# A change to a kernel

A Trainium2 kernel in raw Bass. Each change is traced through the code before it is run; then its result is given, and at the end why.

## The inputs

From the reference program:

~~~python
kernel_name = 'mk_gnn_resnorm_d1_gnn_r8_2b60a8'
~~~

The reference program's inputs, by name, type and shape:

~~~text
x: float32 [1250, 512]
src: int32 [40000]
dst: int32 [40000]
edge_attr_3: float32 [40000, 3]
edge_weight: float32 [40000]
L0_gnn_W1: float32 [128, 128]
L0_gnn_b1: float32 [128]
L0_gnn_W2: float32 [20, 384]
L0_gnn_b2: float32 [384]
L0_gnn_W3: float32 [128, 384]
L0_gnn_b3: float32 [384]
L0_gnn_U: float32 [128, 128]
L0_gnn_V: float32 [128, 128]
L0_gnn_Wu1: float32 [256, 128]
L0_gnn_bu1: float32 [128]
L0_gnn_Wu2: float32 [128, 384]
L0_gnn_bu2: float32 [384]
~~~

## The kernel

This version passes the check below. Parts that the changes do not touch are left out, as marked.

~~~python
from contextlib import ExitStack
import concourse.bass as bass
from concourse import mybir
import numpy as np
F32 = mybir.dt.float32
BF16 = mybir.dt.bfloat16
I32 = mybir.dt.int32
U16 = mybir.dt.uint16
F16 = mybir.dt.float16
ALU = mybir.AluOpType
ACT = mybir.ActivationFunctionType
AX = mybir.AxisListType
P = 128
R_CUT = 1.4415
N_RBF = 20
EPS = 1e-5
MAGIC = 1.5 * 2.0 ** 23
TWO_ONES = float(np.array([0x3F803F80], np.uint32).view(np.float32)[0])
TWO_PI = float(np.nextafter(np.float32(2 * np.pi), np.float32(0)))
TJ = 4
GE = TJ * P
PARTS = 6
STACK = (0, 0, 0, 1, 1, 2)
STACK_W = (0, 1, 2, 0, 1, 0)
CHUNKS = 6
PIECES = 6
PB = 3
def build(nc, x, src, dst, ea, ew, W1, b1, W2, b2, W3, b3, U, V, Wu1, bu1, Wu2, bu2, out):
    N, D = x.shape
    E = src.shape[0]
    C = W1.shape[0]
    C3 = 3 * C
    TW = C3 + 2 * C
    NW = -(-N // P)
    NFULL = N // P
    NTAIL = N - NFULL * P
    NT = -(-E // P)
    NGF = E // GE
    ETAIL = E - NGF * GE
    GR = 81
    NPAD = NW * P
    RROWS = CHUNKS * N_RBF
    CH = GR * GE // CHUNKS
    PC = CH // PIECES
    PW = PC // PB
    GW = CHUNKS * CH
    NC1 = N + 1
    CB = NC1 // 3
# ... lines 49 to 51 left out
    node_table = nc.dram_tensor("node_table", (NPAD, TW), F32, kind="Internal").ap()
    rc_rows = nc.dram_tensor("rc_rows", (2, 3, GR * GE), BF16, kind="Internal").ap()
    part_rows = nc.dram_tensor("part_rows", (3, RROWS, CH), BF16, kind="Internal").ap()
    with ExitStack() as ctx:
        def sb(name, shape, dt=F32):
            return ctx.enter_context(nc.sbuf_tensor(name, shape, dt))
        def sem(name):
            return ctx.enter_context(nc.semaphore(name))
        psum = ctx.enter_context(nc.psum_tensor("psum", [P, 8, 512], F32))
        bank = [psum[:, i, :] for i in range(8)]
        class Region:
            def __init__(self, ap, width):
                self.ap, self.width, self.at = ap, width, 0
            def cut(self, width, dt=F32, rows=P):
                words = width if dt in (F32, I32) else -(-width // 2)
                a = self.ap[0:rows, self.at:self.at + words]
                self.at += words
                assert self.at <= self.width
                if dt in (BF16, F16, U16):
                    return a.bitcast(dt)[:, 0:width]
                return a if dt == F32 else a.bitcast(dt)
# ... lines 73 to 75 left out
        def regions():
            return (Region(radial[:, :].bitcast(F32), GW // 2), Region(work, NW * D + 2 * TJ * TW), Region(side, 9328))
        ident = sb("ident", [P, P])
        node_no = sb("node_no", [P, NPAD + 2], F16)
        ones_bf = sb("ones_bf", [3, P], BF16)
# ... lines 81 to 149 left out
        r_rad, r_work, r_side = regions()
        x1 = r_work.cut(NW * D).rearrange("p (w f) -> p w f", w=NW)
        rows = r_work.cut(2 * TJ * TW).rearrange("p (h j f) -> p h j f", h=2, j=TJ)
        cumul = r_side.cut(NW * (NC1 + 1), U16).rearrange("p (w f) -> p w f", w=NW)
        r_rad, r_work, r_side = regions()
        countsT = r_rad.cut(2 * NW * NPAD, BF16).rearrange("p (r s d) -> p r s d", r=2, s=NW)
        vuv = r_rad.cut(2 * NW * C3)
        vu = vuv.rearrange("p (w k f) -> p w k f", w=NW, k=2)[:, :, 0, :]
        vv = vuv.rearrange("p (w k f) -> p w k f", w=NW, k=2)[:, :, 1, :]
        update_parts = vuv.bitcast(BF16).rearrange("p (w k f) -> p w k f", w=NW, k=3)
        ident_bf = r_rad.cut(P, BF16)
# ... lines 161 to 164 left out
        r_work.cut(NW * D)
        x1T = r_work.cut(2 * D).rearrange("p (b f) -> p b f", b=2)
        sT1 = r_work.cut(NPAD)
        nrm = r_work.cut(NPAD).rearrange("p (w f) -> p w f", w=NW)
        nT = r_work.cut(NPAD)
        r_side.cut(NW * (NC1 + 1), U16)
        h1T = r_side.cut(NPAD)
        counts_b = r_side.cut(NPAD, BF16)
        rest_b = r_side.cut(NPAD, BF16)
        counts_f = h1T[:, 0:N]
        sq = r_side.cut(C3)
        stat = r_side.cut(NW * 12).rearrange("p (w f) -> p w f", w=NW)
        ssq = r_work.cut(2 * C).rearrange("p (b f) -> p b f", b=2)
        prod, dot = sq, ssq[:, 0, :]
        y = x1T
        hh = x1T[:, :, 0:C3]
        names = """ld_x ld_r ld_edges ld_w2 ld_weights pads_set pool_const picks_made dve_const half_pi_set dve_step cos_in
        cos_done rc_made r_split coef_split rc_stored turns_taken turn_made sin_done wave_scaled hi_made wave_less_hi mid_made lo_made
        parts_moved w2_split w2_moved edges_float edges_turned edges_taken span_made span_turned span_max span_row
        ranges_set s_turned s_taken z_made sig_made h_made filter_made filter_taken table_vec_made table_rest_made
        uv_turned uv_taken uv_made uv_set window_summed sums_flushed counts_flushed
        node_added x1T_turned x1T_taken v_made v_taken v_squared norm_sq norm_made norm_turned norm_taken s1_taken
        z1_made sig1_made h1_made gate_made gate_taken update_made counts_made counts_turned counts_copied counts_taken stage3_const most_made most_turned many_set rest_step rest_made rest_turned rest_taken update_hi update_less_hi update_mid update_split
        window_done res_made ln_stats ln_mean var_made std_made ln_scale y_made y_stored turn_read x_residual""".split()
        S = {n: sem(n) for n in names}
# ... lines 190 to 203 left out
        THIRDS = ((0, 512), (512, 1024), (1024, NPAD))
        EARLY = 3
        def out_bank(w):
            return 5 + w if w < EARLY else (w - EARLY) % 4
        def through(n, b):
            return (n + 1 - b) // 2
        def window_range(eng, w):
            first = eng.value_load(rng[0:1, bass.ds(w, 1)], min_val=0, max_val=NT - 1)
            end = eng.value_load(rng[0:1, bass.ds(w + W11, 1)], min_val=1, max_val=NT)
            return first, end
# ... lines 214 to 216 left out
            def load_rows(a, b_, width, done):
                sp.dma_start(a[0:NGF, :], b_[0:NGF * GE * width].rearrange("(g f) -> g f", f=GE * width)).then_inc(done, 16)
                sp.dma_start(a[NGF:NGF + 1, 0:ETAIL * width],
                             b_[NGF * GE * width:E * width].rearrange("(g f) -> g f", g=1)).then_inc(done, 16)
# ... lines 221 to 244 left out
            def load_stack(i):
                sp.wait_ge(parts_stored[i % 2], 16 * (i // 2 + 1))
                if i:
                    sp.wait_ge(S["parts_moved"], 16 * PARTS * i)
                else:
                    sp.wait_ge(S["pads_set"], 7)
                for q, k in enumerate(STACK):
                    sp.dma_start(radial[q * N_RBF:(q + 1) * N_RBF, :].rearrange("p (c f) -> p c f", c=CHUNKS)[:, :, i * PC:(i + 1) * PC],
                                 part_rows[k].rearrange("(n c) f -> n c f", c=CHUNKS)[:, :, i * PC:(i + 1) * PC]
                                 ).then_inc(S["parts_moved"], 16)
# ... lines 255 to 267 left out
        def _(pool):
# ... lines 269 to 284 left out
            g.iota(pick_i, pattern=[[0, N_RBF], [1, CHUNKS]], base=0, channel_multiplier=-1).then_inc(S["pool_const"], 1)
            g.memset(ident[:, :], 0.0).then_inc(S["pool_const"], 1)
            pool.wait_ge(S["pool_const"], 3)
            g.affine_select(out=ident[:, :], in_=ident[:, :], compare_op=ALU.not_equal, fill=1.0, base=0,
                            pattern=[[-1, P]], channel_multiplier=1).then_inc(S["pool_const"], 1)
            g.iota(tile_no_i[:, :], pattern=[[1, TJ]], base=0, channel_multiplier=TJ).then_inc(S["pool_const"], 1)
# ... lines 291 to 318 left out
            def gathers(t, h, q):
# ... lines 320 to 326 left out
                for j in (2 * q, 2 * q + 1):
# ... lines 328 to 330 left out
                    g.indirect_dma_start(
                        out=rows[:, h, j, :], out_offset=None, in_=node_table,
                        in_offset=bass.IndirectOffsetOnAxis(ap=idx[:, h, j:j + 1], axis=0)).then_inc(gathered[h][j], 16)
                pool.reg_add(slot_turns[h][q], slot_turns[h][q], 1)
                pool.reg_mov(slot_free[h][q], after[q])
                pool.reg_add(after[q], after[q], 1)
            def group_gathers(t, end, h):
                gathers(t, h, 0)
                with pool.If(t + 2 < end):
                    gathers(t, h, 1)
                pool.reg_mov(half, 1 - h)
# ... lines 342 to 351 left out
            pool.wait_ge(S["sums_flushed"], NW + 1)
            g.memset(counts_b[:, N:NPAD], 0.0).then_inc(S["stage3_const"], 1)
            g.memset(rest_b[:, N:NPAD], 0.0).then_inc(S["stage3_const"], 1)
            g.tensor_copy(ident_bf, ident[:, :]).then_inc(S["stage3_const"], 1)
            for w in range(NW):
                g.tensor_tensor(x1[:, w, :], x1[:, w, :], xw[:, w, :], ALU.add).then_inc(S["node_added"], 1)
                pool.wait_ge(S["node_added"], w + 1)
                g.tensor_tensor(xw[:, w, :], xw[:, w, :], x1[:, w, :], ALU.add).then_inc(S["x_residual"], 1)
            for w in range(NW):
                pool.wait_ge(S["update_hi"], w + 1)
                g.tensor_tensor(x1[:, w, :], x1[:, w, :], update_parts[:, w, 0, :], ALU.subtract).then_inc(S["update_less_hi"], 1)
                pool.wait_ge(S["update_mid"], w + 1)
                g.tensor_tensor(update_parts[:, w, 2, :], x1[:, w, :], update_parts[:, w, 1, :], ALU.subtract
                                ).then_inc(S["update_split"], 1)
        @block.scalar
        def _(act):
# ... lines 368 to 373 left out
            def load_piece(i, k):
                if i:
                    act.wait_ge(rc_spread[k], i)
                a.dma_start(rc_piece[:, k, :], rc_rows[k, :, 0:GW].rearrange("q (c f) -> (q c) f", c=CHUNKS)
                            [:, i * PC:(i + 1) * PC]).then_inc(rc_loaded[k], 16)
# ... lines 379 to 384 left out
            def take_filter(w):
                b = w % 2
                act.wait_ge(S["filter_made"], w + 1)
                if w >= 2:
                    act.wait_ge(table_stored[b], 16 * (w // 2))
                    act.wait_ge(S["table_vec_made"], w - 1)
                a.copy(first_filter[:, b, :], bank[6 + b][:, 0:C]).then_inc(S["filter_taken"], 1)
                a.copy(table_out[:, b, C3:TW], bank[6 + b][:, C:C3]).then_inc(S["table_rest_made"], 1)
            def store_table(w):
                act.wait_ge(S["table_vec_made"], w + 1)
                act.wait_ge(S["table_rest_made"], w + 1)
                a.dma_start(node_table[w * P:(w + 1) * P, :], table_out[:, w % 2, :]).then_inc(table_stored[w % 2], 16)
            def middle(i):
                act.wait_ge(S["wave_less_hi"], i + 1)
                a.copy(part[:, i % 2, 1, :], wave[:, i % 2, :]).then_inc(S["mid_made"], 1)
            for i in range(PIECES + 1):
                b = i % 2
# ... lines 402 to 414 left out
                if i:
                    act.wait_ge(S["wave_scaled"], i)
                    if i >= 3:
                        act.wait_ge(parts_stored[1 - b], 16 * ((i - 1) // 2))
                    a.copy(part[:, 1 - b, 0, :], wave[:, 1 - b, :]).then_inc(S["hi_made"], 1)
                    for w in (2 * i - 2, 2 * i - 1):
                        if w < NW:
                            take_filter(w)
                if i + 1 < PIECES:
                    load_piece(i + 1, 1)
            middle(PIECES - 1)
            pairs = act.alloc_register("signed_pair")
            turns = [act.alloc_register(f"widening_turn_of_pair{q}") for q in range(2)]
            for reg in [pairs] + turns:
                act.reg_mov(reg, 1)
            act.wait_ge(S["ranges_set"], 1)
            act.wait_ge(S["half_pi_set"], 2)
            act.wait_ge(S["edges_taken"], 6)
            def signs(t, q):
                m = act.snap(pairs)
                n = act.snap(turns[q])
                for j in (2 * q, 2 * q + 1):
                    act.wait_ge(sign_used[j % 2], m)
                    a.activation(sign[:, j % 2, 0:NC1], node_no[:, 1:1 + NC1], ACT.Sign,
                                 bias=src_b[:, bass.ds(t + j, 1)]).then_inc(sign_made[j % 2], 1)
                act.wait_ge(hot_made[q], n)
                a.copy(onehot[:, 2 * q:2 * q + 2, :], onehot_bf[:, 2 * q:2 * q + 2, :]).then_inc(hot_widened[q], 1)
                act.reg_add(pairs, pairs, 1)
                act.reg_add(turns[q], turns[q], 1)
            with act.Fori(0, NW) as w:
                first, end = window_range(act, w)
                with act.Fori(first, end, TJ) as t:
                    signs(t, 0)
                    with act.If(t + 2 < end):
                        signs(t, 1)
                act.wait_ge(S["lo_made"], PIECES)
                for b in range(2):
                    act.wait_ge(parts_stored[b], 16 * through(PIECES, b))
                counted = act.snap(pairs)
                for b in range(2):
                    act.wait_ge(sign_used[b], counted)
                a.activation(cumul[:, bass.ds(w, 1), 0:NC1].rearrange("p a (b f) -> p (a b) f", b=3), psum[:, 5:8, 0:CB],
                             ACT.Identity, bias=count_bias[:, :], scale=0.5).then_inc(S["counts_flushed"], 1)
                act.wait_ge(S["window_summed"], w + 1)
                a.copy(x1[:, bass.ds(w, 1), :], bank[4].unsqueeze(1)).then_inc(S["sums_flushed"], 1)
            for w in range(NW):
                b = w % 2
                act.wait_ge(S["x1T_turned"], w + 1)
                if w >= 2:
                    act.wait_ge(S["v_made"], w - 1)
                    act.wait_ge(S["s1_taken"], w - 1)
                a.copy(x1T[:, b, :], bank[b]).then_inc(S["x1T_taken"], 1)
                act.wait_ge(S["counts_turned"], 3 * w + 1)
                a.copy(countsT[:, 0, 0:4, w * P:(w + 1) * P], bank[6 + w % 2].rearrange("p (k f) -> p k f", f=P)
                       ).then_inc(S["counts_copied"], 1)
                act.wait_ge(S["v_made"], w + 1)
                a.copy(vu[:, w, :], bank[2 + b][:, 0:C3]).then_inc(S["v_taken"], 1)
                a.copy(vv[:, w, :], bank[4 + b][:, 0:C3]).then_inc(S["v_taken"], 1)
                if w:
                    act.wait_ge(S["norm_sq"], w)
                a.activation(sq[:, :], bank[4 + b][:, 0:C3], ACT.Square).then_inc(S["v_squared"], 1)
                if w:
                    act.wait_ge(S["norm_sq"], w)
                    a.activation(nrm[:, w - 1, :], ssq[:, (w - 1) % 2, :], ACT.Sqrt).then_inc(S["norm_made"], 1)
            act.wait_ge(S["norm_sq"], NW)
            a.activation(nrm[:, NW - 1, :], ssq[:, (NW - 1) % 2, :], ACT.Sqrt).then_inc(S["norm_made"], 1)
            for c, (lo, hi) in enumerate(THIRDS):
                act.wait_ge(S["z1_made"], c + 1)
                a.activation(h1T[:, lo:hi], bank[c][:, 0:hi - lo], ACT.Sigmoid, bias=bu1c[:, :]).then_inc(S["sig1_made"], 1)
            for w in range(NW + 2):
                if w < NW:
                    act.wait_ge(S["gate_made"], w + 1)
                    if w >= 2:
                        act.wait_ge(S["update_made"], 2 * (w - 1))
                    a.copy(hh[:, w % 2, :], bank[3 + w % 2][:, 0:C3]).then_inc(S["gate_taken"], 1)
                if 1 <= w <= NW:
                    act.wait_ge(S["update_made"], 2 * w)
                    a.copy(update_parts[:, w - 1, 0, :], x1[:, w - 1, :]).then_inc(S["update_hi"], 1)
                if w >= 2:
                    act.wait_ge(S["update_less_hi"], w - 1)
                    a.copy(update_parts[:, w - 2, 1, :], x1[:, w - 2, :]).then_inc(S["update_mid"], 1)
            for w in range(NW):
                act.wait_ge(S["var_made"], w + 1)
                a.activation(stat[:, w, 9:10], stat[:, w, 8:9], ACT.Sqrt).then_inc(S["std_made"], 1)
        @block.vector
        def _(dve):
            v = nc.vector
            steps = [0]
            def then(ins):
                steps[0] += 1
                ins.then_inc(S["dve_step"], 1)
                dve.wait_ge(S["dve_step"], steps[0])
            v.memset(half_pi[:, :], float(np.pi / 2)).then_inc(S["half_pi_set"], 1)
            v.memset(count_bias[:, :], E / 2 + 0.25).then_inc(S["half_pi_set"], 1)
            v.memset(ones_bf[:, :], 1.0).then_inc(S["dve_const"], 1)
            v.memset(zeros_bf[:, :], 0.0).then_inc(S["dve_const"], 1)
            dve.wait_ge(S["ld_r"], 32)
            v.tensor_scalar(tmp_a, r_r, R_CUT, None, ALU.min).then_inc(S["cos_in"], 1)
            then(v.reciprocal(coef, r_r))
            dve.wait_ge(S["cos_done"], 1)
            k = 0.5 * float(np.sqrt(np.float32(2.0 / R_CUT)))
            then(v.tensor_scalar(tmp_b, tmp_b, 1.0, k, ALU.add, ALU.mult))
            then(v.scalar_tensor_tensor(out=tmp_b, in0=r_r, scalar=R_CUT, in1=tmp_b, op0=ALU.is_lt, op1=ALU.mult))
            v.tensor_tensor(coef, tmp_b, coef, ALU.mult).then_inc(S["rc_made"], 1)
# ... lines 519 to 529 left out
            dve.wait_ge(S["pool_const"], 7)
            then(v.tensor_scalar(pick_f, pick_i, 0.0, None, ALU.is_equal))
            then(v.scalar_tensor_tensor(out=pick_f, in0=pick_i, scalar=-float(CHUNKS), in1=pick_f, op0=ALU.is_equal, op1=ALU.add))
            v.scalar_tensor_tensor(out=pick[:, :, :], in0=pick_i, scalar=-2.0 * CHUNKS, in1=pick_f,
                                   op0=ALU.is_equal, op1=ALU.add).then_inc(S["picks_made"], 1)
            then(v.tensor_scalar(harmonic[:, :], row_i, -(CHUNKS - 1) / 2, 1.0 / CHUNKS, ALU.add, ALU.mult))
            then(v.tensor_scalar(harmonic[:, :], harmonic[:, :], MAGIC, MAGIC, ALU.add, ALU.subtract))
            v.tensor_scalar(harmonic[:, :], harmonic[:, :], 1.0, 1.0 / (2 * R_CUT), ALU.add, ALU.mult).then_inc(S["picks_made"], 1)
            v.tensor_copy(node_no[:, :], node_no_i).then_inc(S["dve_const"], 1)
            dve.wait_ge(S["ld_edges"], 16 * 8)
# ... lines 540 to 545 left out
            then(v.tensor_copy(win_lo[:, :], win_lo_i[:, :]))
            then(v.tensor_reduce(most[:, :], dst_f.rearrange("g (j f) -> g j f", j=TJ), AX.X, ALU.max))
            then(v.tensor_reduce(least[:, :], tmp_a.rearrange("g (j f) -> g j f", j=TJ), AX.X, ALU.min))
            then(v.tensor_scalar(to_last[:, :], tile_no[:, :], -1.0, float(NT), ALU.mult, ALU.add))
            then(v.tensor_scalar(past[:, :], tile_no[:, :], 1.0, None, ALU.add))
            for j in range(TJ):
                then(v.tensor_scalar(in_span[:, :], win_lo[:, :], float(P - 1), least[:, j:j + 1], ALU.add, ALU.is_ge))
                then(v.scalar_tensor_tensor(out=in_span[:, :], in0=win_lo[:, :], scalar=most[:, j:j + 1], in1=in_span[:, :],
                                            op0=ALU.is_le, op1=ALU.mult))
                v.tensor_scalar(span[:, j, 0, :], in_span[:, :], to_last[:, j:j + 1], -float(NT), ALU.mult,
                                ALU.add).then_inc(S["span_made"], 1)
                v.tensor_scalar(span[:, j, 1, :], in_span[:, :], past[:, j:j + 1], None, ALU.mult).then_inc(S["span_made"], 1)
                dve.wait_ge(S["span_made"], 2 * j + 2)
            dve.wait_ge(S["span_turned"], 1)
            v.tensor_reduce(span_t[:, :], bank[5][0:TJ * 2 * W11, 0:GR], AX.X, ALU.max).then_inc(S["span_max"], 1)
            dve.wait_ge(S["span_row"], 1)
            then(v.tensor_reduce(rng_f[:, :, :].rearrange("p a b -> p (a b)"),
                                 bank[5][0:1, 128:128 + TJ * 2 * W11].rearrange("p (j c) -> p c j", j=TJ), AX.X, ALU.max))
            lo_f, end_f = rng_f[0:1, 0, :], rng_f[0:1, 1, :]
            then(v.tensor_scalar(lo_f, lo_f, -1.0, float(NT - 1), ALU.mult, ALU.min))
            then(v.scalar_tensor_tensor(out=end_f, in0=lo_f, scalar=1.0, in1=end_f, op0=ALU.add, op1=ALU.max))
            v.tensor_copy(rng[:, :], rng_f[:, :, :].rearrange("p a b -> p (a b)")).then_inc(S["ranges_set"], 1)
            dve.wait_ge(S["edges_turned"], 5)
            def columns(ap):
                return ap.rearrange("p (g j) -> p j g", j=TJ)
            def turned(i):
                return bank[i][:, 0:TJ * GR].rearrange("p (j g) -> p j g", j=TJ)
            v.tensor_copy(columns(dst_c[:, :]), turned(0)).then_inc(S["edges_taken"], 1)
            v.tensor_copy(columns(src_c[:, :]), turned(1)).then_inc(S["edges_taken"], 1)
            v.tensor_scalar(columns(src_b[:, :]), turned(1), -1.0, 0.5, ALU.mult, ALU.add).then_inc(S["edges_taken"], 1)
            for c in range(3):
                v.tensor_copy(columns(ea_c[:, c]), turned(2 + c)).then_inc(S["edges_taken"], 1)
# ... lines 578 to 580 left out
            for c, (lo, hi) in enumerate(THIRDS):
                dve.wait_ge(S["sig_made"], c + 1)
                v.scalar_tensor_tensor(out=hT[:, lo:hi], in0=bank[5 + c][:, 0:hi - lo], scalar=b1c[:, :], in1=hT[:, lo:hi],
                                       op0=ALU.add, op1=ALU.mult).then_inc(S["h_made"], 1)
            dve.wait_ge(S["uv_turned"], 1)
            v.tensor_copy(uT, bank[6][:, 0:C]).then_inc(S["uv_taken"], 1)
# ... lines 587 to 590 left out
            for i in range(PIECES + 1):
                if i < PIECES:
                    dve.wait_ge(rc_spread[0], i + 1)
                    if i:
                        dve.wait_ge(S["sin_done"], i)
                    v.tensor_scalar(turn, turns_x, harmonic[:, :], None, ALU.mult).then_inc(S["turns_taken"], 1)
                    dve.wait_ge(S["turns_taken"], i + 1)
                    then(v.tensor_scalar(nearest, turn_row, MAGIC, MAGIC, ALU.add, ALU.subtract))
                    v.tensor_tensor(turn_row, turn_row, nearest, ALU.subtract).then_inc(S["turn_made"], 1)
                if i == 0:
# ... lines 601 to 627 left out
            def messages(w, t, h, q):
# ... lines 629 to 642 left out
                                ALU.is_equal).then_inc(hot_made[q], 1)
                dve.wait_ge(products_made[q], n * 2)
                for j in (2 * q, 2 * q + 1):
                    for c in range(3):
                        comp = rows[:, h, j, 0:C3].rearrange("p (c k) -> p c k", k=3)[:, :, c]
                        v.scalar_tensor_tensor(out=comp, in0=rows[:, h, j, D:TW], scalar=ea_c[:, c, bass.ds(t + j, 1)],
                                               in1=comp, op0=ALU.mult, op1=ALU.add).then_inc(msg_made[j], 1)
                dve.reg_add(turns[q], turns[q], 1)
                dve.reg_add(slot_turns[h][q], slot_turns[h][q], 1)
            def group_messages(w, t, end, h):
                messages(w, t, h, 0)
                with dve.If(t + 2 < end):
                    messages(w, t, h, 1)
                dve.reg_add(groups, groups, 1)
                dve.reg_mov(half, 1 - h)
            with dve.Fori(0, NW) as w:
                first, end = window_range(dve, w)
                in_half = dve.snap(half)
                for h in range(2):
                    with dve.If(in_half == h):
                        with dve.Fori(first, end, 2 * TJ) as t:
                            group_messages(w, t, end, h)
                            with dve.If(t + TJ < end):
                                group_messages(w, t + TJ, end, 1 - h)
            def chunk(r, w, c, m):
                k0, k1 = 4 * c, min(NW, 4 * c + 4)
                return v.tensor_copy(countsT[:, r, k0:k1, w * P:(w + 1) * P],
                                     bank[6 + m % 2][:, 0:(k1 - k0) * P].rearrange("p (k f) -> p k f", f=P))
            def difference(out_, w):
                return v.tensor_tensor(out_, cumul[:, w, 1:NC1], cumul[:, w, 0:N], ALU.subtract)
            dve.wait_ge(S["counts_flushed"], NW + 1)
            dve.wait_ge(S["sums_flushed"], NW + 1)
            difference(counts_b[:, 0:N], 0).then_inc(S["counts_made"], 1)
            then(v.tensor_tensor(degree, cumul[:, :, N], cumul[:, :, 0], ALU.subtract))
            v.tensor_reduce(most_edges, degree, AX.X, ALU.max).then_inc(S["most_made"], 1)
            dve.wait_ge(S["most_turned"], 1)
            then(v.tensor_reduce(many_f, bank[7][0:1, 0:P], AX.X, ALU.max))
            v.tensor_scalar(many, many_f, 256.5, None, ALU.is_gt).then_inc(S["many_set"], 1)
            for w in range(NW):
                b = w % 2
                dve.wait_ge(S["x1T_taken"], w + 1)
                v.tensor_copy(sT1[:, w * P:(w + 1) * P], x1T[:, b, C3:D]).then_inc(S["s1_taken"], 1)
                for c in (1, 2):
                    dve.wait_ge(S["counts_turned"], 3 * w + c + 1)
                    chunk(0, w, c, 3 * w + c).then_inc(S["counts_taken"], 1)
                if w + 1 < NW:
                    difference(counts_b[:, 0:N], w + 1).then_inc(S["counts_made"], 1)
                dve.wait_ge(S["v_squared"], w + 1)
                if w >= 2:
                    dve.wait_ge(S["norm_made"], w - 1)
                then(v.tensor_reduce(ssq[:, b, :], sq[:, :].rearrange("p (c k) -> p c k", k=3), AX.X, ALU.add))
                v.tensor_scalar(ssq[:, b, :], ssq[:, b, :], 2.0 ** -115, None, ALU.max).then_inc(S["norm_sq"], 1)
            dve.wait_ge(S["many_set"], 1)
            with dve.If(dve.value_load(many[0:1, 0:1], min_val=0, max_val=1) == 1):
                for w in range(NW):
                    if w:
                        dve.wait_ge(S["rest_turned"], 3 * w)
                    difference(counts_f, w).then_inc(S["rest_step"], 1)
                    difference(counts_b[:, 0:N], w).then_inc(S["rest_step"], 1)
                    dve.wait_ge(S["rest_step"], 2 * w + 2)
                    v.tensor_tensor(rest_b[:, 0:N], counts_f, counts_b[:, 0:N], ALU.subtract).then_inc(S["rest_made"], 1)
                    for c in range(3):
                        dve.wait_ge(S["rest_turned"], 3 * w + c + 1)
                        chunk(1, w, c, c).then_inc(S["rest_taken"], 1)
            for c, (lo, hi) in enumerate(THIRDS):
                dve.wait_ge(S["norm_turned"], min(NW, (c + 1) * 4))
                v.tensor_copy(nT[:, lo:hi], bank[5 + c][:, 0:hi - lo]).then_inc(S["norm_taken"], 1)
            for c, (lo, hi) in enumerate(THIRDS):
                dve.wait_ge(S["sig1_made"], c + 1)
                v.scalar_tensor_tensor(out=h1T[:, lo:hi], in0=bank[c][:, 0:hi - lo], scalar=bu1c[:, :], in1=h1T[:, lo:hi],
                                       op0=ALU.add, op1=ALU.mult).then_inc(S["h1_made"], 1)
            for w in range(NW):
                b = w % 2
                dve.wait_ge(S["gate_taken"], w + 1)
                dve.wait_ge(S["x_residual"], w + 1)
                vec = x1[:, w, 0:C3].rearrange("p (c k) -> p c k", k=3)
                v.tensor_tensor(vec, vu[:, w, :].rearrange("p (c k) -> p c k", k=3),
                                hh[:, b, 0:C].unsqueeze(2).to_broadcast((P, C, 3)), ALU.mult).then_inc(S["update_made"], 1)
                dve.wait_ge(S["update_made"], 2 * w + 1)
                then(v.tensor_tensor(prod[:, :], x1[:, w, 0:C3], vv[:, w, :], ALU.mult))
                then(v.tensor_reduce(dot, prod[:, :].rearrange("p (c k) -> p c k", k=3), AX.X, ALU.add))
                v.tensor_tensor(x1[:, w, C3:D], dot, hh[:, b, 2 * C:C3], ALU.add).then_inc(S["update_made"], 1)
            for w in range(NW):
                res, st = y[:, w % 2, :], stat[:, w, :]
                dve.wait_ge(S["window_done"], w + 1)
                v.tensor_tensor(res, xw[:, w, :], bank[out_bank(w)], ALU.add).then_inc(S["res_made"], 1)
                dve.wait_ge(S["res_made"], w + 1)
                v.bn_stats(st[:, 0:6], res).then_inc(S["ln_stats"], 1)
                dve.wait_ge(S["ln_stats"], w + 1)
                v.bn_aggr(st[:, 6:8], st[:, 0:6]).then_inc(S["ln_mean"], 1)
                dve.wait_ge(S["ln_mean"], w + 1)
                v.tensor_scalar(st[:, 8:9], st[:, 7:8], EPS, None, ALU.add).then_inc(S["var_made"], 1)
                dve.wait_ge(S["std_made"], w + 1)
                v.reciprocal(st[:, 10:11], st[:, 9:10]).then_inc(S["ln_scale"], 1)
# ... lines 737 to 739 left out
        def _(pe):
            mm = nc.tensor.matmul
            turn_ = nc.tensor.transpose
            for j in range(TJ):
                pe.sem_inc(summed[j], 1)
# ... lines 745 to 749 left out
            for i, a in enumerate((dst_f, src_f, ea_k[:, :, 0], ea_k[:, :, 1], ea_k[:, :, 2])):
                for j in range(TJ):
                    last = turn_(bank[i][:, j * GR:(j + 1) * GR], a[:, j * P:(j + 1) * P], ident[0:GR, 0:GR])
                last.then_inc(S["edges_turned"], 1)
            pe.wait_ge(S["span_made"], 2 * TJ)
            turn_(bank[5][0:TJ * 2 * W11, 0:GR], span[:, :, :, :].rearrange("p a b c -> p (a b c)"),
                  ident[0:GR, 0:GR]).then_inc(S["span_turned"], 1)
            pe.wait_ge(S["span_max"], 1)
            turn_(bank[5][0:1, 128:128 + TJ * 2 * W11], span_t[:, :],
                  ident[0:TJ * 2 * W11, 0:TJ * 2 * W11]).then_inc(S["span_row"], 1)
            pe.wait_ge(S["ld_x"], 32)
            pe.wait_ge(S["pads_set"], 6)
            pe.wait_ge(S["ranges_set"], 1)
            for c in range(3):
                for i in range(4 * c, min(NW, 4 * c + 4)):
                    last = turn_(bank[5 + c][:, (i % 4) * P:(i % 4 + 1) * P], xw[:, i, C3:D], ident[:, :])
                last.then_inc(S["s_turned"], 1)
            pe.wait_ge(S["ld_weights"], 16 * 8)
            for c, (lo, hi) in enumerate(THIRDS):
                pe.wait_ge(S["s_taken"], c + 1)
                mm(bank[5 + c][:, 0:hi - lo], w1[:, :], sT[:, lo:hi], start=True, stop=True).then_inc(S["z_made"], 1)
            pe.wait_ge(S["h_made"], 3)
            turn_(bank[6][:, 0:C], u_sb[:, :], ident[:, :]).then_inc(S["uv_turned"], 1)
            pe.wait_ge(S["uv_taken"], 1)
            mm(bank[7][:, 0:C], uT, v_sb[:, :], start=True, stop=True).then_inc(S["uv_made"], 1)
# ... lines 775 to 779 left out
            def spread(i, k):
                pe.wait_ge(rc_loaded[k], 16 * (i + 1))
                if i:
                    pe.wait_ge(S[("turns_taken", "wave_scaled")[k]], i)
                for b in range(PB):
                    last = mm(psum[0:RROWS, k * PB + b, 0:PW], pick[:, :, :].rearrange("p n c -> p (n c)"),
                              rc_piece[:, k, b * PW:(b + 1) * PW], start=True, stop=True)
                last.then_inc(rc_spread[k], 1)
            def filter_of(w):
                if w >= 2:
                    pe.wait_ge(S["table_rest_made"], w - 1)
                mm(bank[6 + w % 2][:, 0:C3], hT[:, w * P:(w + 1) * P], w3[:, :], start=True, stop=False)
                mm(bank[6 + w % 2][:, 0:C3], ones_bf[:, :], bias_parts[:, 0:C3], start=False, stop=True).then_inc(S["filter_made"], 1)
# ... lines 793 to 800 left out
            def basis(t, q):
                if q == 0:
                    last = pe.snap(t + (TJ - 1 + PIECE_TILES))
                    pe.reg_alu(pieces, pe.snap(last * RECIP), 16, ALU.logical_shift_right)
                    pe.reg_alu(pieces_had, pieces, PIECES, ALU.min)
                    pe.reg_alu(pieces_awaited, pieces_had, 1, ALU.max)
                    pe.reg_alu(moved, pieces_awaited, 16 * PARTS, ALU.mult)
                    pe.wait_ge(S["parts_moved"], moved)
                for j in (2 * q, 2 * q + 1):
                    last = mm(bank[j][:, 0:C3], radial[0:RROWS + 3, bass.ds((t + j) * P, P)], w2s[:, :], start=True, stop=True)
                last.then_inc(basis_made[q], 1)
            PIECE_TILES = PC // P
            RECIP = (1 << 16) // PIECE_TILES + 1
# ... lines 814 to 829 left out
            def sums(h, q):
                m, n = pe.snap(pairs), pe.snap(turns[q])
                pe.wait_ge(hot_made[q], n)
                for j in (2 * q, 2 * q + 1):
                    pe.wait_ge(sign_made[j % 2], m)
                    for b in range(3):
                        last = mm(bank[5 + b][:, 0:CB], onehot_bf[:, j, :], sign[:, j % 2, b * CB:(b + 1) * CB],
                                  start=False, stop=True, skip_group_check=True)
                    last.then_inc(sign_used[j % 2], 1)
                if q == 0:
                    pe.wait_ge(products_made[q], n * 2)
                    basis(pe.snap(next_group, min_val=0, max_val=NT - 1), q)
                pe.wait_ge(hot_widened[q], n)
                for j in (2 * q, 2 * q + 1):
                    pe.wait_ge(msg_made[j], n * 3)
                    mm(bank[4], onehot[:, j, :], rows[:, bass.ds(h, 1), j, 0:D].rearrange("p h f -> p (h f)"), start=False,
                       stop=True, skip_group_check=True).then_inc(summed[j], 1)
                pe.reg_add(pairs, pairs, 1)
                pe.reg_add(turns[q], turns[q], 1)
            with pe.Fori(0, NW) as w:
                first, end = window_range(pe, w)
                first_next = pe.value_load(rng[0:1, bass.ds(w + 1, 1)], min_val=0, max_val=NT - 1)
                pe.wait_ge(S["counts_flushed"], w + 1)
                for b in range(3):
                    mm(bank[5 + b][:, 0:CB], zeros_bf[:, 0:P], zeros_bf[:, 0:CB], start=True, stop=True, skip_group_check=True)
                pe.wait_ge(S["sums_flushed"], w + 1)
                mm(bank[4], zeros_bf[:, 0:P], zeros_bf[:, :], start=True, stop=True, skip_group_check=True)
                with pe.Fori(first, end, TJ) as t:
                    pe.reg_alu(over, t + TJ, end, ALU.is_ge)
                    o = pe.snap(over)
                    pe.reg_mov(next_group, pe.snap(t + TJ + o * (first_next - t - TJ), min_val=0, max_val=NT - 1))
                    h = pe.snap(half, min_val=0, max_val=1)
                    sums(h, 0)
                    with pe.If(t + 2 < end):
                        sums(h, 1)
                    basis(pe.snap(next_group, min_val=0, max_val=NT - 1), 1)
                    pe.reg_alu(half, 1, half, ALU.subtract)
                mm(bank[4], zeros_bf[:, 0:P], zeros_bf[:, :], start=False, stop=True, skip_group_check=True
                   ).then_inc(S["window_summed"], 1)
            def turn_chunk(counts, c, m):
                for k in range(4 * c, min(NW, 4 * c + 4)):
                    last = mm(bank[6 + m % 2][:, (k % 4) * P:(k % 4 + 1) * P], counts[:, k * P:(k + 1) * P], ident_bf,
                              start=True, stop=True)
                return last
            pe.wait_ge(S["most_made"], 1)
            turn_(bank[7][0:1, 0:P], most_edges, ident[:, :]).then_inc(S["most_turned"], 1)
            pe.wait_ge(S["many_set"], 1)
            pe.wait_ge(S["stage3_const"], 3)
            for w in range(NW):
                b = w % 2
                pe.wait_ge(S["node_added"], w + 1)
                if w >= 2:
                    pe.wait_ge(S["x1T_taken"], w - 1)
                for i in range(4):
                    last = turn_(bank[b][:, i * P:(i + 1) * P], x1[:, w, i * P:(i + 1) * P], ident[:, :])
                last.then_inc(S["x1T_turned"], 1)
                pe.wait_ge(S["counts_made"], w + 1)
                for c in range(3):
                    m = 3 * w + c
                    if c == 2:
                        pe.wait_ge(S["counts_copied"], w + 1)
                    elif w:
                        pe.wait_ge(S["counts_taken"], 2 * w - 1 + c)
                    turn_chunk(counts_b, c, m).then_inc(S["counts_turned"], 1)
                pe.wait_ge(S["x1T_taken"], w + 1)
                if w >= 2:
                    pe.wait_ge(S["v_squared"], w - 1)
                for i in range(3):
                    lhs = x1T[:, b, i * C:(i + 1) * C]
                    mm(bank[2 + b][:, i * C:(i + 1) * C], lhs, u_sb[:, :], start=True, stop=True)
                    last = mm(bank[4 + b][:, i * C:(i + 1) * C], lhs, uv_sb[:, :], start=True, stop=True)
                last.then_inc(S["v_made"], 1)
            pe.wait_ge(S["v_squared"], NW)
            pe.wait_ge(S["counts_taken"], 2 * NW)
            pe.wait_ge(S["counts_copied"], NW)
            many_edges = pe.value_load(many[0:1, 0:1], min_val=0, max_val=1)
            with pe.If(many_edges == 1):
                for w in range(NW):
                    pe.wait_ge(S["rest_made"], w + 1)
                    for c in range(3):
                        if w or c == 2:
                            pe.wait_ge(S["rest_taken"], 3 * w + (c == 2))
                        turn_chunk(rest_b, c, c).then_inc(S["rest_turned"], 1)
                pe.wait_ge(S["rest_taken"], 3 * NW)
            for w in range(NW):
                pe.wait_ge(S["norm_made"], w + 1)
                turn_(bank[5 + w // 4][:, (w % 4) * P:(w % 4 + 1) * P], nrm[:, w, :], ident[:, :]).then_inc(S["norm_turned"], 1)
            pe.wait_ge(S["s1_taken"], NW)
            for c, (lo, hi) in enumerate(THIRDS):
                pe.wait_ge(S["norm_taken"], c + 1)
                mm(bank[c][:, 0:hi - lo], wu1[:, 0, :], nT[:, lo:hi], start=True, stop=False)
                mm(bank[c][:, 0:hi - lo], wu1[:, 1, :], sT1[:, lo:hi], start=False, stop=True).then_inc(S["z1_made"], 1)
            def second_messages(d, s, r=0):
                n = P if s < NFULL else NTAIL
                for k in range(3):
                    last = mm(bank[out_bank(d)], countsT[0:n, r, s, d * P:(d + 1) * P], update_parts[0:n, s, k, :],
                              start=(r == 0 and s == 0 and k == 0), stop=(r == 0 and s == NW - 1 and k == 2))
                return last
            def rest_and_last(d):
                with pe.If(many_edges == 1):
                    for s in range(NW):
                        second_messages(d, s, 1)
                second_messages(d, NW - 1).then_inc(S["window_done"], 1)
            pe.wait_ge(S["norm_taken"], 3)
            LAG = 3
            for w in range(NW + LAG):
                if w < NW:
                    pe.wait_ge(S["h1_made"], w // 4 + 1)
                    if w >= 2:
                        pe.wait_ge(S["gate_taken"], w - 1)
                    mm(bank[3 + w % 2][:, 0:C3], h1T[:, w * P:(w + 1) * P], wu2[:, :], start=True, stop=False)
# ... lines 941 to 955 left out
_INS = ['x', 'src', 'dst', 'edge_attr_3', 'edge_weight', 'L0_gnn_W1', 'L0_gnn_b1', 'L0_gnn_W2', 'L0_gnn_b2',
        'L0_gnn_W3', 'L0_gnn_b3', 'L0_gnn_U', 'L0_gnn_V', 'L0_gnn_Wu1', 'L0_gnn_bu1', 'L0_gnn_Wu2', 'L0_gnn_bu2']
def kernel(**inputs):
# ... lines 959 to 962 left out
    for name in _INS:
        a = np.ascontiguousarray(inputs[name])
        arrays[f"in_{name}"] = a
        args.append(nc.dram_tensor(f"in_{name}", a.shape, mybir.dt.from_np(a.dtype), kind="ExternalInput").ap())
    out = nc.dram_tensor("out", inputs["x"].shape, F32, kind="ExternalOutput").ap()
# ... lines 968 to 971 left out
~~~

## The check

Each version is built for the chip and then run in the instruction-level simulator with its race detector on. The run must end, and the outputs must be finite and agree with the reference within bounds. A version can fail by a data race, a semaphore race, a deadlock, NaN or inf, wrong values, a read of memory that it has not written, or a refusal by the build. The simulator fills memory that was never written with NaN and refuses most reads of bytes that still belong to an earlier tile.

## Change 1, to the kernel above

~~~diff
--- before.py
+++ after.py
@@ -457,25 +457,27 @@
                              ACT.Identity, bias=count_bias[:, :], scale=0.5).then_inc(S["counts_flushed"], 1)
                 act.wait_ge(S["window_summed"], w + 1)
                 a.copy(x1[:, bass.ds(w, 1), :], bank[4].unsqueeze(1)).then_inc(S["sums_flushed"], 1)
-            for w in range(NW):
-                b = w % 2
-                act.wait_ge(S["x1T_turned"], w + 1)
-                if w >= 2:
-                    act.wait_ge(S["v_made"], w - 1)
-                    act.wait_ge(S["s1_taken"], w - 1)
-                a.copy(x1T[:, b, :], bank[b]).then_inc(S["x1T_taken"], 1)
-                act.wait_ge(S["counts_turned"], 3 * w + 1)
-                a.copy(countsT[:, 0, 0:4, w * P:(w + 1) * P], bank[6 + w % 2].rearrange("p (k f) -> p k f", f=P)
+            for w in range(NW + 1):
+                if w < NW:
+                    act.wait_ge(S["x1T_turned"], w + 1)
+                    if w >= 2:
+                        act.wait_ge(S["v_made"], w - 1)
+                        act.wait_ge(S["s1_taken"], w - 1)
+                    a.copy(x1T[:, w % 2, :], bank[w % 2]).then_inc(S["x1T_taken"], 1)
+                if w == 0:
+                    continue
+                u, b = w - 1, (w - 1) % 2
+                act.wait_ge(S["counts_turned"], 3 * u + 1)
+                a.copy(countsT[:, 0, 0:4, u * P:(u + 1) * P], bank[6 + u % 2].rearrange("p (k f) -> p k f", f=P)
                        ).then_inc(S["counts_copied"], 1)
-                act.wait_ge(S["v_made"], w + 1)
-                a.copy(vu[:, w, :], bank[2 + b][:, 0:C3]).then_inc(S["v_taken"], 1)
-                a.copy(vv[:, w, :], bank[4 + b][:, 0:C3]).then_inc(S["v_taken"], 1)
-                if w:
-                    act.wait_ge(S["norm_sq"], w)
+                act.wait_ge(S["v_made"], u + 1)
+                if u:
+                    act.wait_ge(S["norm_sq"], u)
                 a.activation(sq[:, :], bank[4 + b][:, 0:C3], ACT.Square).then_inc(S["v_squared"], 1)
-                if w:
-                    act.wait_ge(S["norm_sq"], w)
-                    a.activation(nrm[:, w - 1, :], ssq[:, (w - 1) % 2, :], ACT.Sqrt).then_inc(S["norm_made"], 1)
+                a.copy(vv[:, u, :], bank[4 + b][:, 0:C3]).then_inc(S["v_taken"], 1)
+                a.copy(vu[:, u, :], bank[2 + b][:, 0:C3]).then_inc(S["v_taken"], 1)
+                if u:
+                    a.activation(nrm[:, u - 1, :], ssq[:, (u - 1) % 2, :], ACT.Sqrt).then_inc(S["norm_made"], 1)
             act.wait_ge(S["norm_sq"], NW)
             a.activation(nrm[:, NW - 1, :], ssq[:, (NW - 1) % 2, :], ACT.Sqrt).then_inc(S["norm_made"], 1)
             for c, (lo, hi) in enumerate(THIRDS):
@@ -678,20 +680,22 @@
             dve.wait_ge(S["most_turned"], 1)
             then(v.tensor_reduce(many_f, bank[7][0:1, 0:P], AX.X, ALU.max))
             v.tensor_scalar(many, many_f, 256.5, None, ALU.is_gt).then_inc(S["many_set"], 1)
-            for w in range(NW):
-                b = w % 2
-                dve.wait_ge(S["x1T_taken"], w + 1)
-                v.tensor_copy(sT1[:, w * P:(w + 1) * P], x1T[:, b, C3:D]).then_inc(S["s1_taken"], 1)
-                for c in (1, 2):
-                    dve.wait_ge(S["counts_turned"], 3 * w + c + 1)
-                    chunk(0, w, c, 3 * w + c).then_inc(S["counts_taken"], 1)
-                if w + 1 < NW:
-                    difference(counts_b[:, 0:N], w + 1).then_inc(S["counts_made"], 1)
-                dve.wait_ge(S["v_squared"], w + 1)
-                if w >= 2:
-                    dve.wait_ge(S["norm_made"], w - 1)
-                then(v.tensor_reduce(ssq[:, b, :], sq[:, :].rearrange("p (c k) -> p c k", k=3), AX.X, ALU.add))
-                v.tensor_scalar(ssq[:, b, :], ssq[:, b, :], 2.0 ** -115, None, ALU.max).then_inc(S["norm_sq"], 1)
+            for w in range(NW + 1):
+                if w < NW:
+                    dve.wait_ge(S["x1T_taken"], w + 1)
+                    v.tensor_copy(sT1[:, w * P:(w + 1) * P], x1T[:, w % 2, C3:D]).then_inc(S["s1_taken"], 1)
+                    for c in (1, 2):
+                        dve.wait_ge(S["counts_turned"], 3 * w + c + 1)
+                        chunk(0, w, c, 3 * w + c).then_inc(S["counts_taken"], 1)
+                    if w + 1 < NW:
+                        difference(counts_b[:, 0:N], w + 1).then_inc(S["counts_made"], 1)
+                if w:
+                    u, b = w - 1, (w - 1) % 2
+                    dve.wait_ge(S["v_squared"], u + 1)
+                    if u >= 2:
+                        dve.wait_ge(S["norm_made"], u - 1)
+                    then(v.tensor_reduce(ssq[:, b, :], sq[:, :].rearrange("p (c k) -> p c k", k=3), AX.X, ALU.add))
+                    v.tensor_scalar(ssq[:, b, :], ssq[:, b, :], 2.0 ** -115, None, ALU.max).then_inc(S["norm_sq"], 1)
             dve.wait_ge(S["many_set"], 1)
             with dve.If(dve.value_load(many[0:1, 0:1], min_val=0, max_val=1) == 1):
                 for w in range(NW):
@@ -871,18 +875,22 @@
                     last = mm(bank[6 + m % 2][:, (k % 4) * P:(k % 4 + 1) * P], counts[:, k * P:(k + 1) * P], ident_bf,
                               start=True, stop=True)
                 return last
+            def turn_x1(w):
+                pe.wait_ge(S["node_added"], w + 1)
+                if w >= 2:
+                    pe.wait_ge(S["x1T_taken"], w - 1)
+                for i in range(4):
+                    last = turn_(bank[w % 2][:, i * P:(i + 1) * P], x1[:, w, i * P:(i + 1) * P], ident[:, :])
+                last.then_inc(S["x1T_turned"], 1)
+            turn_x1(0)
             pe.wait_ge(S["most_made"], 1)
             turn_(bank[7][0:1, 0:P], most_edges, ident[:, :]).then_inc(S["most_turned"], 1)
             pe.wait_ge(S["many_set"], 1)
             pe.wait_ge(S["stage3_const"], 3)
             for w in range(NW):
                 b = w % 2
-                pe.wait_ge(S["node_added"], w + 1)
-                if w >= 2:
-                    pe.wait_ge(S["x1T_taken"], w - 1)
-                for i in range(4):
-                    last = turn_(bank[b][:, i * P:(i + 1) * P], x1[:, w, i * P:(i + 1) * P], ident[:, :])
-                last.then_inc(S["x1T_turned"], 1)
+                if w + 1 < NW:
+                    turn_x1(w + 1)
                 pe.wait_ge(S["counts_made"], w + 1)
                 for c in range(3):
                     m = 3 * w + c
~~~

### Trace

1. The hunks in order.
- ACT loop: `range(NW)` becomes `range(NW + 1)`. The `x1T` copy runs for w and the rest for u = w - 1. `Square` moves ahead of the `vv` and `vu` copies, and the second `norm_sq` wait goes. It reads banks 0 to 7, writes `x1T`, `countsT`, `sq`, `vu`, `vv`, `nrm`, and raises semaphores `x1T_taken`, `counts_copied`, `v_squared`, `v_taken`, `norm_made`.
- DVE loop: the same skew. `sT1`, `chunk` and `difference` run at w, and the `ssq` reduction at u.
- PE: `turn_x1` becomes a function; `turn_x1(0)` is hoisted above `most_made`, and `turn_x1(w + 1)` runs at the top of trip w. Banks 0 and 1, `x1T_turned`.

2. How large is NW? `side` has 9328 words and `Region.cut` asserts the limit. `bank[4]` against `0:D` gives D = 512, and `C3:D` transposed through `ident` gives C = 128, C3 = 384. With NW = 10 and N = 1250: `cumul` 10*1252/2 = 6260, `h1T` 1280, `counts_b` and `rest_b` 640 each, `sq` 384, `stat` 120; the total is 9324, which fits. NC1 = 1251 = 3*417 suits `CB = NC1 // 3`, and the name `W11` suits NW + 1. NW = 10 is taken, by inference, since the defining lines are left out.

3. Does the hoisted `turn_x1(0)` write bank 0 too early, or read unset `x1`? It waits on `node_added` 1. Pool increments that after `pool.wait_ge(S["sums_flushed"], NW + 1)`, hence after ACT's flush of the last window, which waits on `window_summed` from PE. `basis` wrote bank 0 on PE itself, and earlier products were awaited through `products_made` and `msg_made` (parts of `messages` are left out). `ident` was in use by PE long before. `most_edges` goes to bank 7, a different bank. ACT's earlier write into `x1T`, which overlays `rows`, also follows `window_summed`, after the matmuls that read `rows`. Some gather lines are left out; what is visible closes this.

4. Can the skewed loops deadlock? First trips: PE makes `x1T_turned` 1; ACT w=0 copies and makes `x1T_taken` 1, then continues. PE w=0 runs `turn_x1(1)` with no `x1T_taken` wait, then chunks c=0 and c=1, then at c=2 waits on `counts_copied` 1. ACT w=1 needs `x1T_turned` 2 (already issued), copies `x1T[:, 1]`, sees `counts_turned` 1 and makes `counts_copied` 1. PE finishes c=2, then `v_made` 1. DVE w=0 takes both chunks and makes `counts_made` 2 with no reduction.

5. Middle trip, w=5. PE: `turn_x1(6)` needs `x1T_taken` 5 (ACT trip 4); `counts_made` 6 (DVE trip 4); c=0 and c=1 need `counts_taken` 9 and 10 (DVE trip 4); c=2 needs `counts_copied` 6 (ACT trip 6, u=5). ACT trip 6 reaches that copy after `x1T_turned` 7 (top of PE trip 5), `v_made` 5 (PE trip 4) and `s1_taken` 5 (DVE trip 4). None of these needs the end of PE trip 5. Later, ACT needs `norm_sq` 5, from DVE trip 5 with u=4; that needs `counts_turned` 18, now reachable, and `v_squared` 5 from ACT trip 5. No cycle.

6. Last trips. ACT w=10 skips the first half, with u=9: `counts_turned` 28, then `counts_copied` 10, `v_made` 10, `norm_sq` 9. PE trip 9 skips `turn_x1`. DVE trip 10 waits on `v_squared` 10 and `norm_made` 8, the latter made at ACT u=8. Every count is reached; deadlock is excluded.

7. Is `sq` or `ssq` overwritten early? `Square` for u waits on `norm_sq` u, so the reduction of u-1 has read `sq`. The following `Sqrt` reads `ssq[:, (u - 1) % 2]` under that same wait, so the deleted second wait was redundant. DVE waits on `norm_made` u-1 before reusing the slot. Sound.

8. `v_squared` now rises before the `vv` and `vu` copies have read banks 4+b and 2+b. Inside the loop, may PE overwrite those banks? At PE w=7 it waits on `v_squared` 6 and writes banks 3 and 5, last read by ACT for u=5 in ACT trip 6. PE has also waited on `x1T_taken` 8, made by ACT in trip 7 after both copies. The Trainium skill's PSUM page states that the ScalarE queue is strict FIFO. That closes the loop body, by `pe.wait_ge(S["x1T_taken"], w + 1)`.

9. After the loop there is no later `x1T_taken` to cover the last copies. What covers u=9? It has b=1: `Square` reads `bank[5]` and raises `v_squared` to 10; then `a.copy(vv[:, u, :], bank[4 + b][:, 0:C3])` reads bank 5 and the `vu` copy reads bank 3. PE continues:
 - `pe.wait_ge(S["v_squared"], NW)`: met as `Square` ends, before the `vv` copy;
 - `counts_taken` 20 and `counts_copied` 10: both made without that copy;
 - `many_edges`: skipped or run, its waits are on DVE only;
 - `pe.wait_ge(S["norm_made"], w + 1)` with w=0: needs 1, made at ACT u=1.
 Then `turn_(bank[5 + w // 4][:, (w % 4) * P:...], nrm[:, w, :], ident)` writes bank 5, columns 0 to 127, for w=0, and columns 128 to 511 for w=1 to 3.

10. Does anything else order that write after the `vv` copy of u=9? `v_taken` is waited on by no printed PE line before it. `norm_made` 10 would do, since that `Sqrt` follows the copies on ACT, but transposes 0 to 3 need only 1 to 4. If the many-edges branch runs, DVE's `rest_made` depends on `norm_sq` 10, made from `v_squared` 10; that too does not involve the `vv` copy. In the old order `Square` came after both copies, so `v_squared` NW covered them. Now PE writes bank 5 while ACT reads columns 0 to 383 of it. The skill's PSUM page says that two engines on one bank and quadrant at once raise `PSUM_COLLISION`, so even disjoint columns would collide; here the columns overlap too.

11. Do other banks share the gap? Bank 3, read by `vu` of u=9, is next written by the gate matmul after `h1_made`, which depends on `norm_made` 10, so it is ordered. Banks 0 to 2 for `z1` wait on `norm_taken` and `s1_taken`; bank 2 was last read at u=8, before `v_squared` 10 on ACT. `vu` and `vv` are read by DVE after `gate_taken`, which ACT issues later. Only bank 5 is exposed, and it depends on NW being even, as step 2 has it.

12. Weighing: the skew itself holds, with all counts met and buffers protected. The fault is the moved `v_squared` at u=9: PE's norm transposes into bank 5 are unordered with ACT's `vv` copy on every schedule, and in practice follow directly as `Square` ends. The residual doubt is the inferred NW. The forecast is a data race on PSUM bank 5, reported before any wrong `vv` value reaches the output.

Verdict before the run: it fails with a data race (chance of passing: 6 in 100).

### Result

The version failed with a data race.

~~~text
PsumBankConflict: PSUM bank conflict (core 0): PE WRITE(psum) and the earlier Activation READ(psum) both use PSUM bank 5, partitions 0-31, and nothing orders them: the earlier instruction is Activation instruction #636 and engine PE is only synchronized with Activation instructions through #635.
Prior Instruction I-998 : ACT TensorCopy out=[dt.float32@radial_set+20096:[[20736, 128], [1, 384]]] in=[dt.float32@psum_set+2560:[[4096, 128], [1, 384]]]  update:S[v_taken]++1
Current Instruction I-3289 :  PE Matmult wait:S[norm_made]>=1 out=[dt.float32@psum_set+2560:[[4096, 128], [1, 128]]] in=[dt.float32@ident_set:[[128, 128], [1, 128]], dt.float32@work_set+7424:[[10240, 128], [1, 128]]] start_tensor_calc=True stop_tensor_calc=True is_transpose=True tile_size=(128, 128) tile_position=(0, 0)  update:S[norm_turned]++1
~~~

## Trying a fix

Steps 9 and 10 found this fault. Activation #636 (I-998) is the last `vv` copy from bank 5; #635 is its `Square`. PE's I-3289, the first norm transpose, needs only `norm_made` 1. A PE wait for `v_taken` 2 * NW covers both final copies and keeps `Square` first.

~~~diff
--- before.py
+++ after.py
@@ -909,4 +909,5 @@
                 last.then_inc(S["v_made"], 1)
             pe.wait_ge(S["v_squared"], NW)
+            pe.wait_ge(S["v_taken"], 2 * NW)
             pe.wait_ge(S["counts_taken"], 2 * NW)
             pe.wait_ge(S["counts_copied"], NW)
~~~

Each of NW trips raises `v_taken` twice, so 2 * NW is reached exactly when the last `vu` copy ends, and bank 5 is then free for the transposes. The copies need `v_made` NW and `norm_sq` NW - 1, both reached without any later PE instruction, so no cycle arises. Bank 3 is covered as well. The remaining risk is a later fault that the stopped run hid; the gate and `z1` orderings traced in step 11 make that unlikely. Chance of passing: 94 in 100.

The patched version passed the check.

The run confirms that the skewed version passes with PE held at `v_taken` 2 * NW; the patched version was not run on a chip. The patch cures the fault. It orders slightly more than bank 5 needs: PE also waits for the last `vu` copy, and the many-edges branch, which writes banks 6 and 7, waits too. The same wait just before the norm transposes would leave that branch free.

## Why change 1 failed

The deciding rule is the Trainium skill's PSUM page: two engines on one bank and quadrant at once collide, unarbitrated, with `PSUM_COLLISION` and mostly wrong data for the reader. Before the change both copies preceded `Square` on ACT's in-order queue, so PE's wait for `v_squared` NW covered them. A chip would be exposed to that harm; whether the two overlap in time there was not run.

The trace in hindsight. Steps 9 and 10 decided it. One reason is found false: step 2 says that the lines defining NW are left out, but `N, D = x.shape` and `NW = -(-N // P)` are printed, and so is the shape of `x`. Its value NW = 10 is right; the message settles it, since `nrm` at 7424 is 5120 + 1024 + 1280, and the row step 10240 is 5120 + 8*640. Step 3 leaned partly on left-out parts of `messages` and the gathers; the patched version keeps the hoisted `turn_x1(0)`, which settles that doubt for the simulator. Steps 4 to 6 found the skewed counts reachable, and the patched version also ends. Step 8 found the loop body ordered by `x1T_taken`, and the patched version passes with the in-loop `v_squared` wait unchanged. Step 11, which left only bank 5 exposed, agrees with the report; the pass does not test its claim about bank 3, because the patch also waits for the last `vu` copy. The words of step 12 that the transposes in practice follow directly as `Square` ends are not supported: PE's load of `many` stands between, and so does the many-edges branch where it is taken. The verdict does not need them, since the missing order is enough.

To carry over. When instructions on one engine are reordered around a semaphore increment, list every wait on that semaphore, including those after the loop, and check which accesses, to PSUM banks or to other buffers, now come after the increment and are covered by no other wait, above all in the last trip.
